# A change to a kernel

A Trainium2 kernel in Tile. Each change is traced through the code before it is run; then its result is given, and at the end why.

## The inputs

From the reference program:

~~~python
kernel_name = 'mk_adj_preln_d2_adj_512_d2737d'
def setup_inputs(seed: int = 0):
    np.random.seed(seed)
    _w = jnp.asarray
    def _rec_inputs():
        import jax
        import jax.numpy as jnp
        _gk = jax.random.key(seed)
        x = 7.22e-05 + 1 * jax.random.normal(jax.random.fold_in(_gk, 1), (64, 256, 512), jnp.float32)
        _a = jax.random.bernoulli(jax.random.fold_in(_gk, 2), 0.03125, (256, 256))
        _af = _a.astype(jnp.float32)
        adj = _af
        return x, adj
    x, adj = _rec_inputs()
    def _L0_gnn_setup():
        import jax, jax.numpy as jnp
        import numpy as np
        B, N, D = (8, 2048, 512)
        key = jax.random.key(seed)
        k1, k2, k3, k4, k5 = jax.random.split(key, 5)
        neuron_states = jax.random.normal(k1, (B, N, D), dtype=jnp.float32)
        adjacency = jax.random.randint(k2, (N, N), 0, 2).astype(jnp.float32)
        scale = 1.0 / np.sqrt(D)
        Wq = jax.random.normal(k3, (D, D), dtype=jnp.float32) * scale
        Wk = jax.random.normal(k4, (D, D), dtype=jnp.float32) * scale
        Wv = jax.random.normal(k5, (D, D), dtype=jnp.float32) * scale
        return {'neuron_states': neuron_states, 'adjacency': adjacency, 'Wq': Wq, 'Wk': Wk, 'Wv': Wv}
    _L0_gnn_all = _L0_gnn_setup()
    _L0_gnn_in = {k: v for k, v in _L0_gnn_all.items() if k in ('Wq', 'Wk', 'Wv', )}
    del _L0_gnn_all
    def _L1_gnn_setup():
        import jax, jax.numpy as jnp
        import numpy as np
        B, N, D, O = (8, 4096, 512, 512)
        key = jax.random.key(seed)
        k1, k2, k3, k4 = jax.random.split(key, 4)
        x = jax.random.normal(k1, (B, N, D), dtype=jnp.float32)
        adj = jax.random.uniform(k2, (N, N), dtype=jnp.float32)
        weight = jax.random.normal(k3, (D, O), dtype=jnp.float32) * 0.02
        bias = jax.random.normal(k4, (O,), dtype=jnp.float32) * 0.02
        return {'x': x, 'adj': adj, 'weight': weight, 'bias': bias}
    _L1_gnn_all = _L1_gnn_setup()
    _L1_gnn_in = {k: v for k, v in _L1_gnn_all.items() if k in ('weight', 'bias', )}
    del _L1_gnn_all
    return {
        "x": x,
        "adj": adj,
        "L0_gnn_Wq": _L0_gnn_in["Wq"],
        "L0_gnn_Wk": _L0_gnn_in["Wk"],
        "L0_gnn_Wv": _L0_gnn_in["Wv"],
        "L1_gnn_weight": _L1_gnn_in["weight"],
        "L1_gnn_bias": _L1_gnn_in["bias"],
    }
~~~

## The kernel

This version passes the check below.

~~~python
from contextlib import ExitStack
import concourse.bass as bass
import concourse.tile as tile
from concourse import mybir
from concourse.bass import ts
from concourse.masks import make_identity
from concourse._compat import with_exitstack
F32 = mybir.dt.float32
F32R = mybir.dt.float32r
I32 = mybir.dt.int32
AF = mybir.ActivationFunctionType
ALU = mybir.AluOpType
EngineType = mybir.EngineType
EPS = 1e-5
@with_exitstack
def kernel_body(
    ctx: ExitStack,
    tc: tile.TileContext,
    x: bass.AP,
    adj: bass.AP,
    wq: bass.AP,
    wk: bass.AP,
    wv: bass.AP,
    weight: bass.AP,
    bias: bass.AP,
    out: bass.AP,
):
    nc = tc.nc
    P = 128
    B, N, D = x.shape
    DC = D // P
    NC = N // P
    NB = 2
    TC = NB * NC
    T = NB * N
    NP = B // NB
    HD = D // 2
    HT_ = T // 2
    HC = DC // 2
    S = 32
    xs = x.rearrange("(i b) (c p) d -> i p b c d", b=NB, p=P)
    outs = out.rearrange("(i b) (c p) d -> i p b c d", b=NB, p=P)
    const = ctx.enter_context(tc.tile_pool(name="const", bufs=1))
    twice = ctx.enter_context(tc.tile_pool(name="twice", bufs=2))
    work = ctx.enter_context(tc.tile_pool(name="work", bufs=1))
    whole = ctx.enter_context(tc.tile_pool(name="whole", bufs=2))
    small = ctx.enter_context(tc.tile_pool(name="small", bufs=3))
    ps_m = ctx.enter_context(tc.tile_pool(name="ps_m", bufs=8, space=bass.MemoryType.PSUM))
    X, H, HL, G, V, R, H2, Y = ({} for _ in range(8))
    ring = [const.tile([P, NB, NC, D], F32, name=f"x_ring{n}") for n in range(5)]
    blocks = const.tile([P, TC, DC, P], F32, name="blocks")
    def load(i, queue=nc.sync):
        X[i] = ring[i % len(ring)]
        queue.dma_start(out=X[i], in_=xs[i])
    wq_sb = work.tile([P, DC, D], F32, tag="g", name="wq_sb")
    wk_sb = twice.tile([P, DC, D], F32, tag="v", name="wk_sb")
    wv_sb = work.tile([P, DC, D], F32, tag="h2", name="wv_sb")
    adj_sb = work.tile([P, NC, N], F32, tag="placed", name="adj_sb")
    w_sb = const.tile([P, DC, D], F32, name="w_sb")
    bias_bc = const.tile([P, D], F32, name="bias_bc")
    nc.scalar.dma_start(out=adj_sb, in_=adj.rearrange("(c p) n -> p c n", p=P))
    for e in range(DC):
        nc.sync.dma_start(out=wq_sb[:, e], in_=wq[e * P : (e + 1) * P, :])
        nc.scalar.dma_start(out=wk_sb[:, e], in_=wk[e * P : (e + 1) * P, :])
    load(0)
    ones = const.tile([P, 1], F32, name="ones")
    nc.gpsimd.memset(ones, 1.0)
    warm = const.tile([P, P], F32, name="warm")
    nc.gpsimd.memset(warm, 0.0)
    ident = const.tile([P, P], F32, name="ident")
    make_identity(nc, ident)
    def load_wv():
        nc.scalar.dma_start(out=wv_sb, in_=wv.rearrange("(c p) d -> p c d", p=P))
    def load_w_and_bias():
        nc.scalar.dma_start(out=w_sb, in_=weight.rearrange("(c p) d -> p c d", p=P))
        nc.scalar.dma_start(
            out=bias_bc, in_=bass.AP(tensor=bias.tensor, offset=bias.offset, ap=[[0, P], [1, D]])
        )
    def flat(t):
        return t.rearrange("p b c d -> p (b c) d")
    def right_blocks(w):
        return lambda j, k: w[:, j * HC : (j + 1) * HC, k * HD : (k + 1) * HD]
    def right_operands(b, t):
        sub = nc.vector.tensor_sub
        diff = t[3] if len(t) > 3 else b(0, 1)
        steps = [
            lambda: sub(t[1], b(1, 1), b(0, 1)),
            lambda: sub(diff, b(0, 1), b(0, 0)),
            lambda: sub(t[0], b(1, 1), diff),
            lambda: sub(t[2], b(1, 0), t[0]),
        ]
        return {1: b(0, 0), 2: b(1, 0), 3: b(1, 1), 4: t[2], 5: diff, 6: t[0], 7: t[1]}, steps
    def weight_operands(w, name):
        t = const.tile([P, 3, HC, HD], F32, name=f"{name}_t")
        return right_operands(right_blocks(w), [t[:, n] for n in range(3)])
    def run(steps):
        for step in steps:
            step()
    def left_blocks(at):
        return lambda i, j: at[:, j * HC : (j + 1) * HC, i]
    def left_factors(a, s):
        v = nc.vector
        steps = [
            lambda: v.tensor_sub(s[0], a(0, 0), a(1, 0)),
            lambda: v.tensor_add(a(1, 0), a(1, 0), a(1, 1)),
            lambda: v.tensor_sub(s[1], a(1, 0), a(0, 0)),
            lambda: v.tensor_sub(s[2], a(0, 1), s[1]),
        ]
        return {1: a(0, 0), 2: a(0, 1), 3: s[2], 4: a(1, 1), 5: a(1, 0), 6: s[1], 7: s[0]}, steps
    def left_operands(pool, at, tag, i):
        s = pool.tile([P, 3, HC, HT_], F32, tag=tag, name=f"{tag}_{i}")
        return left_factors(left_blocks(at), [s[:, n] for n in range(3)])
    def winograd_steps(product, take, early=False):
        bank_a = ps_m.tile([P, 512], F32, tag="pm", name="bank_a")
        bank_c = ps_m.tile([P, 512], F32, tag="pm", name="bank_c")
        bank_b = ps_m.tile([P, 512], F32, tag="pm", name="bank_b")
        order = [
            (bank_a, 1, True, 0, 0, True),
            (bank_c, 5, True, 1, 1, True),
            (bank_a, 6, False, 0, 1, True),
            (bank_c, 3, False, 0, 1, False),
            (bank_a, 7, False, 1, 1, False),
            (bank_b, 2, True, 0, 0, False),
            (bank_a, 4, False, 1, 0, True),
        ]
        if early:
            order.insert(1, order.pop(5))
        def step(bank, n, start, i, k, first):
            product(bank, n, start)
            take(i, k, bank, first)
        return [(lambda args=args: step(*args)) for args in order]
    def winograd(product, take, side={}, early=False):
        for at, step in enumerate(winograd_steps(product, take, early)):
            step()
            run(side.get(at, ()))
    def product_tokens_moving(left, right):
        def product(bank, n, start):
            for e in range(HC):
                for d in range(HC):
                    nc.tensor.matmul(
                        bank[:, e * HT_ : (e + 1) * HT_], right[n][:, d, ts(e, P)], left[n][:, d, :],
                        start=(start and e == 0 and d == 0), stop=(d == HC - 1),
                        skip_group_check=True,
                    )
        return product
    def product_weights_moving(left, right):
        def product(bank, n, start):
            for b in range(NB):
                for d in range(HC):
                    nc.tensor.matmul(
                        bank[:, b * HD : (b + 1) * HD], left[n][:, d, ts(b, P)], right[n][:, d, :],
                        start=(start and b == 0 and d == 0), stop=(d == HC - 1),
                        skip_group_check=True,
                    )
        return product
    def product_of_tokens(left, right):
        def product(bank, n, start):
            for b in range(NB):
                for d in range(HC):
                    nc.tensor.matmul(
                        bank[:, ts(b, P)], right[n][:, d, ts(b, P)], left[n][:, d, ts(b, P)],
                        start=(start and b == 0 and d == 0), stop=(d == HC - 1),
                        skip_group_check=True,
                    )
        return product
    def norm(src):
        st = small.tile([P, TC, 6], F32, tag="st", name="st")
        mv = small.tile([P, TC, 2], F32, tag="mv", name="mv")
        rs = small.tile([P, TC], F32, tag="rs", name="rs")
        nb = small.tile([P, TC], F32, tag="nb", name="nb")
        def chunk(c):
            nc.vector.bn_stats(st[:, c, :], src[:, c, :])
            nc.vector.bn_aggr(mv[:, c, :], st[:, c, :])
        def root():
            nc.vector.tensor_scalar(rs, mv[:, :, 1], 0.0, EPS, op0=ALU.max, op1=ALU.add)
            nc.scalar.activation(rs, rs, AF.Sqrt)
        def end():
            nc.vector.reciprocal(rs, rs)
            nc.vector.scalar_tensor_tensor(nb, mv[:, :, 0], -1.0, rs, op0=ALU.mult, op1=ALU.mult)
        def relu(dst, c):
            nc.scalar.activation(
                dst, src[:, c, :], AF.Relu, bias=nb[:, c : c + 1], scale=rs[:, c : c + 1]
            )
        return [(lambda c=c: chunk(c)) for c in range(TC)], root, end, relu
    def norm_by_scalar(src, scratch):
        sm = small.tile([P, TC], F32, tag="sm", name="sm")
        sq = small.tile([P, TC], F32, tag="sq", name="sq")
        rs = small.tile([P, TC], F32, tag="rs", name="rs")
        nb = small.tile([P, TC], F32, tag="nb", name="nb")
        def total(c):
            nc.scalar.activation(scratch[:, c, :], src[:, c, :], AF.Copy, accum_out=sm[:, c : c + 1])
        def mean():
            nc.vector.tensor_single_scalar(sm, sm, -1.0 / D, op=ALU.mult)
        def square(c):
            nc.scalar.activation(
                scratch[:, c, :], src[:, c, :], AF.Square, bias=sm[:, c : c + 1],
                accum_out=sq[:, c : c + 1],
            )
        def root():
            nc.vector.tensor_scalar(sq, sq, 0.0, EPS * D, op0=ALU.max, op1=ALU.add)
            nc.scalar.activation(rs, sq, AF.Sqrt, scale=1.0 / D)
        def end():
            nc.vector.reciprocal(rs, rs)
            nc.vector.tensor_tensor(nb, sm, rs, ALU.mult)
        def relu(c):
            nc.scalar.activation(
                scratch[:, c, :], src[:, c, :], AF.Relu, bias=nb[:, c : c + 1], scale=rs[:, c : c + 1]
            )
        def each(f):
            return [(lambda c=c: f(c)) for c in range(TC)]
        return each(total), mean, each(square), root, end, each(relu)
    def ln0(i):
        if i == 0:
            H[i] = blocks.rearrange("p c d e -> p c (d e)")
        else:
            H[i] = work.tile([P, TC, D], F32, tag="hy", name=f"h_{i}")
        h = H[i]
        chunks, root, end, relu = norm(flat(X[i]))
        return chunks, root, end, [(lambda c=c: relu(h[:, c, :], c)) for c in range(TC)]
    def ln0_by_scalar(i):
        H[i] = work.tile([P, TC, D], F32, tag="hy", name=f"h_{i}")
        return norm_by_scalar(flat(X[i]), H[i])
    def new_ht(i):
        return twice.tile([P, DC, NC, NB * P], F32, tag="ht", name=f"ht_{i}")
    def transposes_by_matmul(i):
        h, ht = H.pop(i), new_ht(i)
        for d in range(DC):
            pt = ps_m.tile([P, T], F32, tag="pm", name="pt")
            for half in range(NC):
                for b in range(NB):
                    nc.tensor.transpose(
                        pt[:, ts(half * NB + b, P)], h[:, b * NC + half, ts(d, P)], ident
                    )
            nc.scalar.copy(ht[:, d].rearrange("p h t -> p (h t)"), pt)
        HL[i], sums = left_operands(twice, ht, "hs", i)
        return sums
    def place_blocks(i):
        h = H.pop(i)
        hv = h.rearrange("p c (d e) -> p c d e", e=P)
        for j in range(P // S):
            for k in range(P // S):
                nc.sync.dma_start(
                    out=blocks[ts(j, S), :, :, ts(k, S)], in_=hv[ts(k, S), :, :, ts(j, S)]
                )
    def transpose_blocks(i):
        ht = new_ht(i)
        by_half = blocks.rearrange("p (b h) d n -> p b h d n", b=NB)
        def step(d, half):
            nc.vector.transpose(
                ht[:, d, half].rearrange("p (b n) -> p b n", b=NB), by_half[:, :, half, d]
            )
        HL[i], sums = left_operands(twice, ht, "hs", i)
        return [(lambda d=d, k=k: step(d, k)) for d in range(DC) for k in range(NC)], sums
    def project_g(i, side={}):
        g = work.tile([P, DC, NC, HT_], F32, tag="g", name=f"g_{i}")
        def take(t, k, bank, first):
            dst = g[:, k * HC : (k + 1) * HC, t, :]
            src = bank.rearrange("p (e t) -> p e t", e=HC)
            if first:
                nc.scalar.copy(dst, src)
            else:
                nc.vector.tensor_add(dst, src, dst)
        winograd(product_tokens_moving(HL[i], m_right), take, side)
        G[i] = g
    def spare_blocks():
        room = blocks.rearrange("p c d e -> p (c d e)")
        return [room[:, ts(n, 512)].rearrange("p (a b) -> p a b", a=2) for n in range(3)]
    def g_operands(i, room=None):
        g = G[i]
        if room is None:
            t = work.tile([P, 3, HC, HT_], F32, tag="ys", name=f"gt_{i}")
            room = [t[:, n] for n in range(3)]
        G[i], steps = right_operands(lambda j, k: g[:, j * HC : (j + 1) * HC, k], room)
        return steps
    def v_products(i):
        V[i] = twice.tile([P, NB, NC, D], F32, tag="v", name=f"v_{i}")
        def take(t, k, bank, first):
            dst = V[i][:, :, t, k * HD : (k + 1) * HD]
            src = bank.rearrange("p (b e) -> p b e", b=NB)
            if first:
                nc.scalar.copy(dst, src)
            else:
                nc.vector.tensor_add(dst, src, dst)
        return product_weights_moving(HL[i], wv_right), take
    def project_v(i, side={}):
        winograd(*v_products(i), side)
    def scores(i, side={}, by_matmul=False):
        left, right = HL.pop(i), G.pop(i)
        rel = work.tile([P, NB, NC, N], F32, tag="rel", name=f"rel_{i}")
        placed = work.tile([P, NB, NC, NC, P], F32, tag="placed", name=f"placed_{i}")
        turned = work.tile([P, NB, NC, NC, P], F32, tag="turned", name=f"turned_{i}")
        rn = small.tile([P, NB, NC], F32, tag="rn", name="rn")
        R[i] = turned, rel
        def take(t, k, bank, first):
            dst = rel[:, :, k, ts(t, P)]
            src = bank[:, :HT_].rearrange("p (b m) -> p b m", b=NB)
            if first:
                nc.scalar.copy(dst, src)
            else:
                nc.vector.tensor_add(dst, src, dst)
        def mask(k):
            nc.vector.tensor_mul(
                rel[:, :, k], rel[:, :, k], adjt_sb[:, k : k + 1, :].to_broadcast([P, NB, N])
            )
        def square_sum(b, k):
            nc.scalar.activation(
                placed[:, b, k].rearrange("p t n -> p (t n)"), rel[:, b, k], AF.Square,
                accum_out=rn[:, b, k : k + 1],
            )
        def root():
            nc.scalar.activation(rn, rn, AF.Sqrt)
        def inverse():
            nc.vector.reciprocal(rn, rn)
        def scale(b, k):
            nc.scalar.activation(rel[:, b, k], rel[:, b, k], AF.Copy, scale=rn[:, b, k : k + 1])
        def place():
            rv = rel.rearrange("p b k (t m) -> p (b k t) m", m=P)
            pv = placed.rearrange("p b k t n -> p (b k t) n")
            for j in range(P // S):
                for k in range(P // S):
                    nc.sync.dma_start(out=pv[ts(j, S), :, ts(k, S)], in_=rv[ts(k, S), :, ts(j, S)])
        def turn(b, k):
            nc.vector.transpose(turned[:, b, :, k], placed[:, b, k])
        def each(f):
            return [(lambda b=b, k=k: f(b, k)) for k in range(NC) for b in range(NB)]
        def turn_at_once():
            for b in range(NB):
                pt = ps_m.tile([P, T], F32, tag="pm", name="pr")
                for t in range(NC):
                    for k in range(NC):
                        nc.tensor.transpose(
                            pt[:, ts(t * NC + k, P)], rel[:, b, k, ts(t, P)], ident
                        )
                nc.scalar.copy(turned[:, b].rearrange("p t k n -> p (t k n)"), pt)
        winograd(product_of_tokens(left, right), take, side)
        if by_matmul:
            masks = [lambda: mask(0), lambda: mask(1)]
            return masks, each(square_sum), root, inverse, rn, turn_at_once
        return (
            [lambda: mask(0), lambda: mask(1)], each(square_sum), root, inverse, each(scale), place,
            each(turn),
        )
    def attend(i, side={}, scale=None):
        rel, v, xt = R.pop(i)[0], flat(V.pop(i)), flat(X[i])
        for b in range(NB):
            for n in range(NC):
                c = b * NC + n
                pm = ps_m.tile([P, 512], F32, tag="pm", name="pu")
                for m in range(NC):
                    nc.tensor.matmul(
                        pm[:, :D], rel[:, b, m, n], v[:, b * NC + m, :],
                        start=(m == 0), stop=(m == NC - 1),
                    )
                if scale is None:
                    nc.vector.tensor_add(xt[:, c, :], pm[:, :D], xt[:, c, :])
                else:
                    nc.vector.scalar_tensor_tensor(
                        xt[:, c, :], pm[:, :D], scale[:, b, n : n + 1], xt[:, c, :],
                        op0=ALU.mult, op1=ALU.add,
                    )
                run(side.get(c, ()))
    def attend_operands(i):
        turned, rel = R.pop(i)
        v, t = V.pop(i), spare_blocks()
        room = rel.rearrange("p b k m -> p (b k m)")
        left, left_steps = left_factors(
            lambda n, m: turned[:, :, m, n],
            [room[:, ts(j, HT_)].rearrange("p (b n) -> p b n", b=NB) for j in range(3)],
        )
        right, right_steps = right_operands(
            lambda m, k: v[:, :, m, ts(k, HD)], t
        )
        R[i] = left, right
        return right_steps, left_steps
    def attend_and_v(i, side):
        xt, (left, right) = X[i], R.pop(i)
        def product(bank, n, start):
            for b in range(NB):
                nc.tensor.matmul(
                    bank[:, ts(b, HD)], left[n][:, b], right[n][:, b],
                    start=(start and b == 0), stop=True, skip_group_check=True,
                )
        def take(t, k, bank, first):
            dst = xt[:, :, t, ts(k, HD)]
            nc.vector.tensor_add(dst, bank.rearrange("p (b e) -> p b e", b=NB), dst)
        both = zip(winograd_steps(product, take), winograd_steps(*v_products(i + 1)))
        for at, (step, v_step) in enumerate(both):
            step()
            v_step()
            run(side.get(at, ()))
    def ln1(i, exact):
        xt = flat(X[i])
        chunks, root, end, relu = norm(xt)
        H2[i] = work.tile([P, 2, TC, D], F32R if exact else F32, tag="h2", name=f"h2_{i}")
        dst, whole_h = H2[i], {}
        if not exact:
            H2[i] = dst[:, 0]
        def relu_bias(c):
            if exact:
                whole_h[c] = whole.tile([P, D], F32, tag="h2c", name="h2c")
            relu(whole_h[c] if exact else dst[:, 0, c, :], c)
            nc.gpsimd.tensor_tensor(xt[:, c, :], xt[:, c, :], bias_bc, ALU.add)
        def upper(c):
            if exact:
                nc.scalar.copy(dst[:, 0, c, :], whole_h[c])
        def lower(c):
            if exact:
                nc.vector.tensor_sub(dst[:, 1, c, :], whole_h[c], dst[:, 0, c, :].bitcast(F32))
        def each(f):
            return [(lambda c=c: f(c)) for c in range(TC)]
        return chunks, root, end, each(relu_bias), each(upper), each(lower)
    def gather(i, exact, side={}):
        h2 = H2.pop(i)
        if exact:
            terms = [(h2[:, s], adjt_r[:, m, :], m) for m in range(NC) for s in range(2)]
        else:
            terms = [(h2, adjt_sb[:, m, :], m) for m in range(NC)]
        y = work.tile([P, DC, NC, NB, P], F32, tag="hy", name=f"yt_{i}")
        for b in range(NB):
            for d0 in range(0, DC, 2):
                pm = ps_m.tile([P, 2, N], F32, tag="pm", name="py")
                for d in range(2):
                    for n, (left, right, m) in enumerate(terms):
                        nc.tensor.matmul(
                            pm[:, d, :], left[:, b * NC + m, ts(d0 + d, P)], right,
                            start=(n == 0), stop=(n == len(terms) - 1),
                        )
                nc.scalar.copy(
                    y[:, d0 : d0 + 2, :, b, :], pm.rearrange("p d (h n) -> p d h n", h=NC)
                )
                run(side.get(b * 2 + d0 // 2, ()))
        Y[i], steps = left_operands(work, y.rearrange("p d h b n -> p d h (b n)"), "ys", i)
        return steps
    def mix(i, side={}, early=False):
        xt = X.pop(i)
        last, taken = i + 1 == NP, set()
        def take(t, k, bank, first):
            block = (slice(None), slice(None), t, slice(k * HD, (k + 1) * HD))
            nc.vector.tensor_add(xt[block], bank.rearrange("p (b e) -> p b e", b=NB), xt[block])
            if last and ((t, k) in taken or (t, k) == (1, 0)):
                nc.sync.dma_start(out=outs[i][block], in_=xt[block])
            taken.add((t, k))
        winograd(product_weights_moving(Y.pop(i), w_right), take, side, early)
        if not last:
            nc.gpsimd.dma_start(out=outs[i], in_=xt)
    def by_slot(*works):
        side = {}
        for work_items in works:
            for n, items in work_items.items():
                side[n] = side.get(n, []) + list(items)
        return side
    def layer_1(parts):
        root, end, relus, uppers, lowers = parts
        return {
            0: [root, end, relus[0], relus[1]],
            1: [uppers[0], uppers[1]],
            2: [lowers[0], relus[2], lowers[1], relus[3]],
            3: [uppers[2], uppers[3]],
            4: [lowers[2]],
            5: [lowers[3]],
        }
    def before_pairs():
        root_table = small.tile([P, 1], F32, tag="rt", name="root_table")
        nc.scalar.activation(root_table, ones, AF.Sqrt)
        pz = ps_m.tile([P, 512], F32, tag="pm", name="pz")
        for _ in range(8):
            nc.tensor.matmul(pz[:, :P], warm, warm, start=True, stop=True)
        m_left, left_steps = left_operands(
            work, wq_sb.rearrange("p c (h n) -> p c h n", h=NC), "ys", "m"
        )
        wk_t = work.tile([P, 4, HC, HD], F32, tag="hy", name="wk_t")
        m_factors, right_steps = right_operands(right_blocks(wk_sb), [wk_t[:, n] for n in range(4)])
        low = work.tile([P, NC * N], I32, tag="rel", name="low")
        stats, root, end, relus = ln0(0)
        def look():
            nc.vector.tensor_single_scalar(
                low, adj_sb.rearrange("p c n -> p (c n)").bitcast(I32), 0xFFF, op=ALU.bitwise_and
            )
            nc.vector.tensor_reduce(low_max, low, axis=mybir.AxisListType.X, op=ALU.max)
            pf = ps_m.tile([P, 512], F32, tag="pm", name="pf")
            nc.tensor.matmul(pf[0:1, 0:1], low_max, ones, start=True, stop=True)
            nc.vector.tensor_copy(low_any, pf[0:1, 0:1])
        def transpose_adj():
            pt = ps_m.tile([P, 512], F32, tag="pm", name="pta")
            for m in range(NC):
                for n in range(NC):
                    nc.tensor.transpose(
                        pt[:, m * N + n * P : m * N + (n + 1) * P], adj_sb[:, n, ts(m, P)], ident
                    )
            nc.scalar.copy(adjt_sb, pt[:, : NC * N].rearrange("p (m n) -> p m n", m=NC))
        def transpose_wv():
            for d in range(DC):
                pt = ps_m.tile([P, 512], F32, tag="pm", name="ptw")
                for e in range(DC):
                    nc.tensor.transpose(pt[:, ts(e, P)], wv_sb[:, e, ts(d, P)], ident)
                if d < HC:
                    nc.scalar.copy(wvt_sb[:, d, :], pt[:, :D])
                else:
                    nc.vector.tensor_copy(wvt_sb[:, d, :], pt[:, :D])
        def take(t, k, bank, first):
            dst = m_sb[:, t * HC : (t + 1) * HC, k * HD : (k + 1) * HD]
            src = bank.rearrange("p (c e) -> p c e", c=HC)
            if first:
                nc.scalar.copy(dst, src)
            else:
                nc.vector.tensor_add(dst, src, dst)
        look()
        transpose_adj()
        run([right_steps[1], left_steps[0], left_steps[1]])
        winograd(product_weights_moving(m_left, m_factors), take, {
            0: [load_wv],
            1: [left_steps[2], right_steps[2]],
            2: stats[0:2] + [lambda: load(1, nc.scalar)],
            3: [left_steps[3]] + stats[2:4] + [root, right_steps[0], lambda: load(2, nc.scalar)],
            4: [end] + relus + [right_steps[3]],
            5: m_steps[0:3] + [transpose_wv],
            6: m_steps[3:4],
        }, early=True)
    adjt_sb = const.tile([P, NC, N], F32, name="adjt_sb")
    adjt_r = const.tile([P, NC, N], F32R, name="adjt_r")
    low_max = const.tile([P, 1], F32, name="low_max")
    low_any = const.tile([1, 1], I32, name="low_any")
    m_sb = const.tile([P, DC, D], F32, name="m_sb")
    wvt_sb = const.tile([P, DC, D], F32, name="wvt_sb")
    m_right, m_steps = weight_operands(m_sb, "m")
    wv_right, wv_steps = weight_operands(wvt_sb, "wv")
    w_right, w_steps = weight_operands(w_sb, "w")
    in_order = {EngineType.PE, EngineType.DVE, EngineType.Activation}
    with tc.manual_schedule(engines=in_order):
        before_pairs()
    inexact = nc.values_load(low_any[0:1, 0:1], min_val=0, max_val=P * 0xFFF)
    assert NP > 5
    def pairs(exact):
        with tc.manual_schedule(engines=in_order):
            sums = first_pairs(exact)
            for i in range(1, NP - 3):
                if i + 4 < NP:
                    load(i + 4)
                sums = steady(i, exact, sums)
            last_pairs(exact, sums)
    def first_pairs(exact):
        sums = transposes_by_matmul(0)
        stats, root, end, relus = ln0(1)
        run(sums)
        project_g(0, {
            0: stats[0:1] + [lambda: load(3, nc.scalar)],
            1: stats[1:2] + [lambda: load(4, nc.scalar)],
            2: stats[2:4] + [root, load_w_and_bias], 3: [end] + relus,
            4: wv_steps[0:2], 5: wv_steps[2:3], 6: wv_steps[3:4],
        })
        place_blocks(1)
        turned1, sums1 = transpose_blocks(1)
        gs = g_operands(0)
        stats, root, end, relus = ln0(2)
        project_v(0, {
            0: gs[0:2], 1: gs[2:3] + stats[0:1], 2: gs[3:4] + stats[1:2], 3: stats[2:3],
            4: stats[3:4] + [root], 5: [end], 6: turned1[0:2],
        })
        masks, squares, norm_root, inverse, scales, place, turns = scores(0, {
            0: turned1[2:4], 1: turned1[4:6], 2: turned1[6:8], 3: relus[0:1] + sums1[0:1],
            4: relus[1:2] + sums1[1:2], 5: relus[2:3], 6: relus[3:4],
        })
        place_blocks(2)
        stats, root, end, relus = ln0(3)
        project_g(1, {
            0: sums1[2:4] + masks[0:1], 1: masks[1:2] + squares[0:2] + stats[0:1],
            2: squares[2:4] + stats[1:2], 3: [norm_root] + stats[2:3],
            4: [inverse] + scales + [place] + stats[3:4] + [root], 5: [end] + w_steps[0:1],
            6: w_steps[1:4],
        })
        gs = g_operands(1)
        turned2, sums2 = transpose_blocks(2)
        project_v(1, {
            0: gs[0:2], 1: gs[2:3] + turned2[0:2], 2: gs[3:4] + turned2[2:4] + relus[0:2],
            3: turned2[4:6] + relus[2:4], 4: turned2[6:8], 5: turns[0:2], 6: turns[2:4],
        })
        place_blocks(3)
        masks, squares, norm_root, inverse, scales, place, turns = scores(1, {
            0: sums2[0:1], 1: sums2[1:2], 2: sums2[2:3], 6: sums2[3:4],
        })
        stats, *parts = ln1(0, exact)
        attend(0, by_slot({c: [stats[c]] for c in range(TC)}, {
            0: masks[0:1], 1: masks[1:2] + squares[0:2], 2: squares[2:4] + [norm_root],
        }))
        turned3, sums3 = transpose_blocks(3)
        if exact:
            nc.vector.tensor_copy(adjt_r, adjt_sb)
        project_g(2, by_slot(layer_1(parts), {
            1: [inverse], 3: scales + [place], 4: turned3[0:1], 5: turned3[1:2], 6: turned3[2:4],
        }))
        v_steps, rel_steps = attend_operands(1)
        y_steps = gather(0, exact, {0: turned3[4:6], 1: turned3[6:7], 2: turned3[7:8]})
        run(y_steps[0:2])
        mix(0, {
            0: y_steps[2:3], 1: y_steps[3:4] + v_steps[0:1], 2: v_steps[1:2], 3: v_steps[2:4],
            4: turns, 5: rel_steps,
        })
        return sums3
    def steady(i, exact, sums):
        gs = g_operands(i + 1)
        totals, mean, row_squares, root0, end0, relus0 = ln0_by_scalar(i + 3)
        stats, root, end, relus, uppers, lowers = ln1(i, exact)
        halves = [stats[b * NC + t] for t in range(NC) for b in range(NB)]
        attend_and_v(i, {
            0: totals[0:2], 1: totals[2:4] + [mean], 2: row_squares[0:2] + gs[0:2],
            3: row_squares[2:4] + [root0, end0] + gs[2:3], 4: relus0[0:2] + gs[3:4] + sums[0:1],
            5: relus0[2:4] + sums[1:3], 6: sums[3:4] + halves[0:2],
        })
        place_blocks(i + 3)
        masks, squares, norm_root, inverse, scales, place, turns = scores(i + 1, {
            0: halves[2:3], 1: halves[3:4] + [root], 2: [end], 3: relus[0:1],
            4: relus[1:2], 5: uppers[0:1], 6: uppers[1:2],
        })
        turned, sums = transpose_blocks(i + 3)
        project_g(i + 2, {
            0: masks[0:1] + lowers[0:1] + relus[2:3],
            1: masks[1:2] + lowers[1:2] + relus[3:4],
            2: uppers[2:4] + squares[0:2],
            3: lowers[2:3] + squares[2:4] + [norm_root],
            4: lowers[3:4] + [inverse] + scales + [place],
            5: turned[0:3],
            6: turned[3:8],
        })
        v_steps, rel_steps = attend_operands(i + 1)
        y_steps = gather(i, exact, {n: v_steps[n : n + 1] for n in range(4)})
        run(y_steps[0:2])
        mix(i, {0: y_steps[2:3], 1: y_steps[3:4], 4: turns, 5: rel_steps})
        return sums
    def last_pairs(exact, sums):
        a, b, c = NP - 3, NP - 2, NP - 1
        gs = g_operands(b)
        stats, root, end, relus, uppers, lowers = ln1(a, exact)
        halves = [stats[e * NC + t] for t in range(NC) for e in range(NB)]
        attend_and_v(a, {
            1: sums[0:1], 2: gs[0:2], 3: gs[2:3], 4: gs[3:4], 5: sums[1:2], 6: halves[0:2],
        })
        masks, squares, norm_root, inverse, scales, place, turns = scores(b, {
            0: halves[2:3], 1: halves[3:4] + [root], 2: [end], 3: relus[0:1],
            4: relus[1:2], 5: uppers[0:1], 6: uppers[1:2] + sums[2:4],
        })
        project_g(c, {
            0: masks[0:1] + lowers[0:1] + relus[2:3],
            1: masks[1:2] + lowers[1:2] + relus[3:4],
            2: uppers[2:4] + squares[0:2],
            3: lowers[2:3] + squares[2:4] + [norm_root],
            4: lowers[3:4] + [inverse] + scales + [place],
        })
        y_steps = gather(a, exact)
        gs = g_operands(c, spare_blocks())
        project_v(c, {
            0: gs[0:1], 1: gs[1:2], 2: gs[2:3] + y_steps[0:1], 3: gs[3:4], 4: y_steps[1:2],
            5: y_steps[2:4], 6: turns,
        })
        masks, squares, norm_root, inverse, rn, turn_at_once = scores(c, by_matmul=True)
        stats, *parts = ln1(b, exact)
        attend(b, by_slot({n: [stats[n]] for n in range(TC)}, {
            1: masks[0:1], 2: masks[1:2] + squares[0:2], 3: squares[2:4],
        }))
        mix(a, by_slot({0: [norm_root, inverse]}, layer_1(parts)))
        turn_at_once()
        y_steps = gather(b, exact)
        stats, *parts = ln1(c, exact)
        attend(c, {0: [stats[0], y_steps[0]], 1: [stats[1], y_steps[1]], 2: [stats[2]], 3: [stats[3]]}, rn)
        mix(b, by_slot({0: y_steps[2:3], 1: y_steps[3:4]}, layer_1(parts)))
        y_steps = gather(c, exact)
        run(y_steps[0:2])
        mix(c, {0: y_steps[2:4]})
    first = dict(X), H[0]
    with tc.If(inexact < 1) as either:
        pairs(True)
    X.update(first[0])
    H[0] = first[1]
    with either.Else():
        pairs(False)
_INS = ["x", "adj", "L0_gnn_Wq", "L0_gnn_Wk", "L0_gnn_Wv", "L1_gnn_weight", "L1_gnn_bias"]
_OUTS = [((64, 256, 512), "float32")]
def kernel(**inputs):
    import numpy as _np
    import concourse.bacc as _bacc
    import concourse.tile as _tile
    from concourse import mybir as _mybir
    from concourse.bass_utils import run_bass_kernel_spmd as _run
    nc = _bacc.Bacc("TRN2", target_bir_lowering=False, num_devices=1)
    arrays, args = {}, []
    for name in _INS:
        a = _np.ascontiguousarray(inputs[name])
        arrays[f"in_{name}_dram"] = a
        args.append(nc.dram_tensor(f"in_{name}_dram", a.shape, _mybir.dt.from_np(a.dtype), kind="ExternalInput").ap())
    for i, (shape, dtype) in enumerate(_OUTS):
        dt = _mybir.dt.from_np(_np.dtype(dtype))
        args.append(nc.dram_tensor(f"out_{i}_dram", shape, dt, kind="ExternalOutput").ap())
    with _tile.TileContext(nc) as tc:
        kernel_body(tc, *args)
    r = _run(nc, [arrays], core_ids=[0])
    got = tuple(r.results[0][f"out_{i}_dram"] for i in range(len(_OUTS)))
    return got[0]
~~~

## The check

Each version is built for the chip and then run in the instruction-level simulator with its race detector on. The run must end, and the outputs must be finite and agree with the reference within bounds. A version can fail by a data race, a semaphore race, a deadlock, NaN or inf, wrong values, a read of memory that it has not written, or a refusal by the build. The simulator fills memory that was never written with NaN and refuses most reads of bytes that still belong to an earlier tile. Tile gives a tile its slot at its first write; tiles of one tag take their slots in the order in which the code first writes them, while other ready work may be reordered; a deadlock over slots is found when the kernel is built.

## Change 1, to the kernel above

~~~diff
--- before.py
+++ after.py
@@ -46,7 +46,7 @@
     whole = ctx.enter_context(tc.tile_pool(name="whole", bufs=2))
     small = ctx.enter_context(tc.tile_pool(name="small", bufs=3))
     ps_m = ctx.enter_context(tc.tile_pool(name="ps_m", bufs=8, space=bass.MemoryType.PSUM))
-    X, H, HL, G, V, R, H2, Y = ({} for _ in range(8))
+    X, H, HL, G, V, R, H2, Y, HL2, Y2 = ({} for _ in range(10))
     ring = [const.tile([P, NB, NC, D], F32, name=f"x_ring{n}") for n in range(5)]
     blocks = const.tile([P, TC, DC, P], F32, name="blocks")
     def load(i, queue=nc.sync):
@@ -93,6 +93,11 @@
     def weight_operands(w, name):
         t = const.tile([P, 3, HC, HD], F32, name=f"{name}_t")
         return right_operands(right_blocks(w), [t[:, n] for n in range(3)])
+    def second_right(factor, name):
+        t = const.tile([P, 4, P], F32, name=f"{name}_t")
+        return right_operands(lambda j, k: factor[:, j, ts(k, P)], [t[:, n] for n in range(4)])
+    def second_left(factor, room):
+        return left_factors(lambda i, j: factor[:, j, ts(i, P)], [room[:, n] for n in range(4)])
     def run(steps):
         for step in steps:
             step()
@@ -100,13 +105,14 @@
         return lambda i, j: at[:, j * HC : (j + 1) * HC, i]
     def left_factors(a, s):
         v = nc.vector
+        total = s[3] if len(s) > 3 else a(1, 0)
         steps = [
             lambda: v.tensor_sub(s[0], a(0, 0), a(1, 0)),
-            lambda: v.tensor_add(a(1, 0), a(1, 0), a(1, 1)),
-            lambda: v.tensor_sub(s[1], a(1, 0), a(0, 0)),
+            lambda: v.tensor_add(total, a(1, 0), a(1, 1)),
+            lambda: v.tensor_sub(s[1], total, a(0, 0)),
             lambda: v.tensor_sub(s[2], a(0, 1), s[1]),
         ]
-        return {1: a(0, 0), 2: a(0, 1), 3: s[2], 4: a(1, 1), 5: a(1, 0), 6: s[1], 7: s[0]}, steps
+        return {1: a(0, 0), 2: a(0, 1), 3: s[2], 4: a(1, 1), 5: total, 6: s[1], 7: s[0]}, steps
     def left_operands(pool, at, tag, i):
         s = pool.tile([P, 3, HC, HT_], F32, tag=tag, name=f"{tag}_{i}")
         return left_factors(left_blocks(at), [s[:, n] for n in range(3)])
@@ -129,8 +135,43 @@
             product(bank, n, start)
             take(i, k, bank, first)
         return [(lambda args=args: step(*args)) for args in order]
+    def second_level(matmul, add):
+        bank = ps_m.tile([P, 512], F32, tag="pm", name="bank_d")
+        at_a, at_b, at_c = (bank[:, ts(r, P)] for r in range(3))
+        def group_1():
+            matmul(at_a, 1, True)
+            matmul(at_c, 5, False)
+            add(0, 0, at_a)
+            add(1, 1, at_c)
+        def group_2():
+            matmul(at_a, 6, False)
+            matmul(at_c, 3, False)
+            add(0, 1, at_a)
+        def group_3():
+            matmul(at_a, 7, False)
+            matmul(at_b, 2, False)
+            add(1, 1, at_a)
+            add(0, None, bank[:, P : 3 * P])
+        def group_4():
+            matmul(at_a, 4, False)
+            add(1, 0, at_a)
+        return group_1, group_2, group_3, group_4
+    def two_level_steps(product, take, matmul, add, spacer):
+        one, five, six, three, seven, _, four = winograd_steps(product, take)
+        groups = second_level(matmul, add)
+        return [
+            lambda: run([one]),
+            lambda: run([five]),
+            lambda: run([six, groups[0]]),
+            lambda: run([three, groups[1]]),
+            lambda: run([seven, groups[2]]),
+            lambda: run([spacer, groups[3]] if spacer else [groups[3]]),
+            lambda: run([four]),
+        ]
     def winograd(product, take, side={}, early=False):
-        for at, step in enumerate(winograd_steps(product, take, early)):
+        run_steps(winograd_steps(product, take, early), side)
+    def run_steps(steps, side):
+        for at, step in enumerate(steps):
             step()
             run(side.get(at, ()))
     def product_tokens_moving(left, right):
@@ -234,6 +275,10 @@
             nc.scalar.copy(ht[:, d].rearrange("p h t -> p (h t)"), pt)
         HL[i], sums = left_operands(twice, ht, "hs", i)
         return sums
+    def second_of_h(i):
+        room = work.tile([P, 4, P], F32, tag="hs2", name=f"hs2_{i}")
+        HL2[i], steps = second_left(HL[i][2], room)
+        return steps
     def place_blocks(i):
         h = H.pop(i)
         hv = h.rearrange("p c (d e) -> p c d e", e=P)
@@ -251,7 +296,7 @@
             )
         HL[i], sums = left_operands(twice, ht, "hs", i)
         return [(lambda d=d, k=k: step(d, k)) for d in range(DC) for k in range(NC)], sums
-    def project_g(i, side={}):
+    def project_g(i, side={}, second=False, spacer=None):
         g = work.tile([P, DC, NC, HT_], F32, tag="g", name=f"g_{i}")
         def take(t, k, bank, first):
             dst = g[:, k * HC : (k + 1) * HC, t, :]
@@ -260,7 +305,21 @@
                 nc.scalar.copy(dst, src)
             else:
                 nc.vector.tensor_add(dst, src, dst)
-        winograd(product_tokens_moving(HL[i], m_right), take, side)
+        product = product_tokens_moving(HL[i], m_right)
+        if not second:
+            winograd(product, take, side)
+        else:
+            def matmul(out, n, start):
+                nc.tensor.matmul(
+                    out, m_second[n], HL2[i][n], start=start, stop=True, skip_group_check=True
+                )
+            def add(t, k, sums):
+                if k is None:
+                    dst, sums = g[:, 0:HC, 0, ts(t, P)], sums.rearrange("p (e t) -> p e t", e=HC)
+                else:
+                    dst = g[:, k, 0, ts(t, P)]
+                nc.vector.tensor_add(dst, sums, dst)
+            run_steps(two_level_steps(product, take, matmul, add, spacer), side)
         G[i] = g
     def spare_blocks():
         room = blocks.rearrange("p c d e -> p (c d e)")
@@ -284,6 +343,17 @@
         return product_weights_moving(HL[i], wv_right), take
     def project_v(i, side={}):
         winograd(*v_products(i), side)
+    def second_weights_moving(left, right, x):
+        def matmul(out, n, start):
+            nc.tensor.matmul(out, left[n], right[n], start=start, stop=True, skip_group_check=True)
+        def add(b, k, sums):
+            dst = x[:, b, 0, 0:HD] if k is None else x[:, b, 0, ts(k, P)]
+            nc.vector.tensor_add(dst, sums, dst)
+        return matmul, add
+    def v_steps_by_two_levels(i):
+        products = v_products(i)
+        second = second_weights_moving(HL2.pop(i), wv_second, V[i])
+        return two_level_steps(*products, *second, None)
     def scores(i, side={}, by_matmul=False):
         left, right = HL.pop(i), G.pop(i)
         rel = work.tile([P, NB, NC, N], F32, tag="rel", name=f"rel_{i}")
@@ -372,7 +442,7 @@
         )
         R[i] = left, right
         return right_steps, left_steps
-    def attend_and_v(i, side):
+    def attend_steps(i):
         xt, (left, right) = X[i], R.pop(i)
         def product(bank, n, start):
             for b in range(NB):
@@ -383,9 +453,11 @@
         def take(t, k, bank, first):
             dst = xt[:, :, t, ts(k, HD)]
             nc.vector.tensor_add(dst, bank.rearrange("p (b e) -> p b e", b=NB), dst)
-        both = zip(winograd_steps(product, take), winograd_steps(*v_products(i + 1)))
-        for at, (step, v_step) in enumerate(both):
-            step()
+        return winograd_steps(product, take)
+    def attend_and_v(i, first_done, steps, side):
+        for at, (step, v_step) in enumerate(zip(steps, v_steps_by_two_levels(i + 1))):
+            if at or not first_done:
+                step()
             v_step()
             run(side.get(at, ()))
     def ln1(i, exact):
@@ -409,29 +481,35 @@
         def each(f):
             return [(lambda c=c: f(c)) for c in range(TC)]
         return chunks, root, end, each(relu_bias), each(upper), each(lower)
-    def gather(i, exact, side={}):
+    def gather_steps(i, exact):
         h2 = H2.pop(i)
         if exact:
             terms = [(h2[:, s], adjt_r[:, m, :], m) for m in range(NC) for s in range(2)]
         else:
             terms = [(h2, adjt_sb[:, m, :], m) for m in range(NC)]
         y = work.tile([P, DC, NC, NB, P], F32, tag="hy", name=f"yt_{i}")
-        for b in range(NB):
-            for d0 in range(0, DC, 2):
-                pm = ps_m.tile([P, 2, N], F32, tag="pm", name="py")
-                for d in range(2):
-                    for n, (left, right, m) in enumerate(terms):
-                        nc.tensor.matmul(
-                            pm[:, d, :], left[:, b * NC + m, ts(d0 + d, P)], right,
-                            start=(n == 0), stop=(n == len(terms) - 1),
-                        )
-                nc.scalar.copy(
-                    y[:, d0 : d0 + 2, :, b, :], pm.rearrange("p d (h n) -> p d h n", h=NC)
-                )
-                run(side.get(b * 2 + d0 // 2, ()))
-        Y[i], steps = left_operands(work, y.rearrange("p d h b n -> p d h (b n)"), "ys", i)
+        def step(b, d0):
+            pm = ps_m.tile([P, 2, N], F32, tag="pm", name="py")
+            for d in range(2):
+                for n, (left, right, m) in enumerate(terms):
+                    nc.tensor.matmul(
+                        pm[:, d, :], left[:, b * NC + m, ts(d0 + d, P)], right,
+                        start=(n == 0), stop=(n == len(terms) - 1),
+                    )
+            nc.scalar.copy(
+                y[:, d0 : d0 + 2, :, b, :], pm.rearrange("p d (h n) -> p d h n", h=NC)
+            )
+        Y[i], sums = left_operands(work, y.rearrange("p d h b n -> p d h (b n)"), "ys", i)
+        return [(lambda b=b, d0=d0: step(b, d0)) for b in range(NB) for d0 in range(0, DC, 2)], sums
+    def gather(i, exact, side={}):
+        steps, sums = gather_steps(i, exact)
+        run_steps(steps, side)
+        return sums
+    def second_of_y(i):
+        room = work.tile([P, 4, P], F32, tag="ys2", name=f"ys2_{i}")
+        Y2[i], steps = second_left(Y[i][2], room)
         return steps
-    def mix(i, side={}, early=False):
+    def mix(i, side={}, early=False, spacer=None):
         xt = X.pop(i)
         last, taken = i + 1 == NP, set()
         def take(t, k, bank, first):
@@ -440,7 +518,12 @@
             if last and ((t, k) in taken or (t, k) == (1, 0)):
                 nc.sync.dma_start(out=outs[i][block], in_=xt[block])
             taken.add((t, k))
-        winograd(product_weights_moving(Y.pop(i), w_right), take, side, early)
+        product = product_weights_moving(Y.pop(i), w_right)
+        if i in Y2:
+            second = second_weights_moving(Y2.pop(i), w_second, xt)
+            run_steps(two_level_steps(product, take, *second, spacer), side)
+        else:
+            winograd(product, take, side, early)
         if not last:
             nc.gpsimd.dma_start(out=outs[i], in_=xt)
     def by_slot(*works):
@@ -525,6 +608,9 @@
     m_right, m_steps = weight_operands(m_sb, "m")
     wv_right, wv_steps = weight_operands(wvt_sb, "wv")
     w_right, w_steps = weight_operands(w_sb, "w")
+    m_second, m_second_steps = second_right(m_right[2], "m2")
+    wv_second, wv_second_steps = second_right(wv_right[2], "wv2")
+    w_second, w_second_steps = second_right(w_right[2], "w2")
     in_order = {EngineType.PE, EngineType.DVE, EngineType.Activation}
     with tc.manual_schedule(engines=in_order):
         before_pairs()
@@ -533,11 +619,12 @@
     def pairs(exact):
         with tc.manual_schedule(engines=in_order):
             sums = first_pairs(exact)
+            attends, late = attend_steps(1), []
             for i in range(1, NP - 3):
                 if i + 4 < NP:
                     load(i + 4)
-                sums = steady(i, exact, sums)
-            last_pairs(exact, sums)
+                sums, attends, late = steady(i, exact, sums, attends, late, first_done=i > 1)
+            last_pairs(exact, sums, attends, late)
     def first_pairs(exact):
         sums = transposes_by_matmul(0)
         stats, root, end, relus = ln0(1)
@@ -572,11 +659,12 @@
         turned2, sums2 = transpose_blocks(2)
         project_v(1, {
             0: gs[0:2], 1: gs[2:3] + turned2[0:2], 2: gs[3:4] + turned2[2:4] + relus[0:2],
-            3: turned2[4:6] + relus[2:4], 4: turned2[6:8], 5: turns[0:2], 6: turns[2:4],
+            3: turned2[4:6] + relus[2:4], 4: turned2[6:8] + wv_second_steps,
+            5: m_second_steps + turns[0:2], 6: turns[2:4],
         })
         place_blocks(3)
         masks, squares, norm_root, inverse, scales, place, turns = scores(1, {
-            0: sums2[0:1], 1: sums2[1:2], 2: sums2[2:3], 6: sums2[3:4],
+            0: sums2[0:1], 1: sums2[1:2], 2: sums2[2:3], 6: sums2[3:4] + w_second_steps,
         })
         stats, *parts = ln1(0, exact)
         attend(0, by_slot({c: [stats[c]] for c in range(TC)}, {
@@ -589,49 +677,57 @@
             1: [inverse], 3: scales + [place], 4: turned3[0:1], 5: turned3[1:2], 6: turned3[2:4],
         }))
         v_steps, rel_steps = attend_operands(1)
+        h_second = second_of_h(2)
         y_steps = gather(0, exact, {0: turned3[4:6], 1: turned3[6:7], 2: turned3[7:8]})
         run(y_steps[0:2])
         mix(0, {
             0: y_steps[2:3], 1: y_steps[3:4] + v_steps[0:1], 2: v_steps[1:2], 3: v_steps[2:4],
-            4: turns, 5: rel_steps,
+            4: turns, 5: rel_steps, 6: h_second,
         })
         return sums3
-    def steady(i, exact, sums):
+    def steady(i, exact, sums, attends, late, first_done):
         gs = g_operands(i + 1)
         totals, mean, row_squares, root0, end0, relus0 = ln0_by_scalar(i + 3)
         stats, root, end, relus, uppers, lowers = ln1(i, exact)
         halves = [stats[b * NC + t] for t in range(NC) for b in range(NB)]
-        attend_and_v(i, {
-            0: totals[0:2], 1: totals[2:4] + [mean], 2: row_squares[0:2] + gs[0:2],
-            3: row_squares[2:4] + [root0, end0] + gs[2:3], 4: relus0[0:2] + gs[3:4] + sums[0:1],
-            5: relus0[2:4] + sums[1:3], 6: sums[3:4] + halves[0:2],
+        attend_and_v(i, first_done, attends, {
+            0: late[0:3] + totals[0:2], 1: late[3:4] + totals[2:4] + [mean] + sums[0:1],
+            2: row_squares[0:2] + sums[1:3], 3: row_squares[2:4] + [root0, end0] + sums[3:4],
+            4: relus0[0:2] + gs[0:1], 5: relus0[2:4] + gs[1:3], 6: gs[3:4] + halves[0:1],
         })
         place_blocks(i + 3)
+        h_second = second_of_h(i + 2)
         masks, squares, norm_root, inverse, scales, place, turns = scores(i + 1, {
-            0: halves[2:3], 1: halves[3:4] + [root], 2: [end], 3: relus[0:1],
-            4: relus[1:2], 5: uppers[0:1], 6: uppers[1:2],
+            0: halves[1:2], 1: halves[2:3], 2: halves[3:4], 3: [root], 4: [end] + relus[0:1],
+            5: relus[1:2], 6: uppers[0:2] + h_second,
         })
         turned, sums = transpose_blocks(i + 3)
+        y_products, y_steps = gather_steps(i, exact)
         project_g(i + 2, {
             0: masks[0:1] + lowers[0:1] + relus[2:3],
             1: masks[1:2] + lowers[1:2] + relus[3:4],
-            2: uppers[2:4] + squares[0:2],
-            3: lowers[2:3] + squares[2:4] + [norm_root],
-            4: lowers[3:4] + [inverse] + scales + [place],
-            5: turned[0:3],
-            6: turned[3:8],
-        })
+            2: uppers[2:4] + squares[0:2] + turned[0:2],
+            3: lowers[2:3] + squares[2:4] + [norm_root] + turned[2:4],
+            4: lowers[3:4] + [inverse] + scales + [place] + turned[4:5],
+            5: turned[5:8],
+        }, second=True, spacer=y_products[0])
         v_steps, rel_steps = attend_operands(i + 1)
-        y_steps = gather(i, exact, {n: v_steps[n : n + 1] for n in range(4)})
+        run_steps(y_products[1:], {0: v_steps[0:1], 1: v_steps[1:2]})
         run(y_steps[0:2])
-        mix(i, {0: y_steps[2:3], 1: y_steps[3:4], 4: turns, 5: rel_steps})
-        return sums
-    def last_pairs(exact, sums):
+        y_second = second_of_y(i)
+        attends = attend_steps(i + 1)
+        mix(i, {
+            0: y_steps[2:3], 1: y_steps[3:4] + y_second[0:2], 2: y_second[2:4],
+            4: turns, 5: rel_steps[0:2],
+        }, spacer=attends[0])
+        return sums, attends, v_steps[2:3] + rel_steps[2:4] + v_steps[3:4]
+    def last_pairs(exact, sums, attends, late):
         a, b, c = NP - 3, NP - 2, NP - 1
         gs = g_operands(b)
         stats, root, end, relus, uppers, lowers = ln1(a, exact)
         halves = [stats[e * NC + t] for t in range(NC) for e in range(NB)]
-        attend_and_v(a, {
+        run(late)
+        attend_and_v(a, True, attends, {
             1: sums[0:1], 2: gs[0:2], 3: gs[2:3], 4: gs[3:4], 5: sums[1:2], 6: halves[0:2],
         })
         masks, squares, norm_root, inverse, scales, place, turns = scores(b, {
~~~

### Trace

1. Hunks in order.
- `HL2`, `Y2`: new Python dicts.
- `second_right`, `second_left`: const tiles `[P,4,P]`, and four slices of a room tile.
- `left_factors`: optional fourth temporary `total`.
- `second_level`, `two_level_steps`, `run_steps`: one new PSUM tile `bank_d` (tag `pm`); product 2 and its `bank_b` step are dropped.
- `second_of_h`, `second_of_y`: work tags `hs2`, `ys2`.
- `project_g`, `v_steps_by_two_levels`, `mix`: use the second level.
- `attend_steps`: the attend product is split, and its first step moves into the previous `mix` as a spacer.
- `gather_steps`: the first gather step moves into `project_g`.
- `m_second`, `wv_second`, `w_second`: three const tiles.
- `first_pairs`, `steady`, `last_pairs`: steps move between slots, and `late` is carried over.

2. Algebra of `second_level`. `at_a` holds P1, then P1+P6, then P1+P6+P7, then all of those plus P4. `at_c` holds P5, then P5+P3. `at_b` holds P2. The adds give C00=P1+P2, C11=P5+(P1+P6+P7), C01=(P1+P6)+(P5+P3) and C10=P1+P6+P7+P4. This is the outer schedule's formula. `bank[:, P : 3 * P]` puts `at_b` at k=0 and `at_c` at k=1, as `add(0, None, ...)` expects.

3. Do the flags suit one bank? `matmul(at_a, 1, True)` clears the whole bank's written bits. By the Trainium skill's PSUM page, a matmul without the first flag overwrites where the bit is clear and adds where it is set. So `matmul(at_c, 5, False)` and `matmul(at_b, 2, False)` overwrite, and later writes to `at_a` and `at_c` add. No second start occurs in the bank. DVE reads of `at_a` and PE writes to the same tile are tracked accesses of one tensor, which Tile serializes by bank.

4. Shapes. `HL[i][2]` is `ht[:, 2:4, 0]`, `[P,2,256]`, with batch in 128-column halves. Thus `factor[:, j, ts(i,P)]` is contraction chunk j, batch i. In `project_g`, `m_second[n]` is stationary, so the output is features by tokens, and `g[:, k, 0, ts(t,P)]` matches. For `v` and `mix` the token factor is stationary, so the output is tokens by features; `x[:, b, 0, ts(k,P)]` lies in the outer (0,0) block. Each DVE add has one PSUM input and one SBUF input, which is legal.

5. Are raw factors destroyed? The outer `left_factors` changes only a(1,0) and `right_operands` only b(0,1). Entry 2 is a(0,1) or b(1,0), both untouched. Inner factors use `s[3]` and `t[3]`, so nothing is changed in place there. The other callers pass three temporaries and keep `total = a(1, 0)`.

6. Destination initialised before the inner adds? `one` copies bank_a into block (0,0) of `g` or `V` at step 0; `groups[0]` comes at step 2. In `mix`, `xt` already holds data.

7. `hs2` for i=1. `h_second` for pair 2 runs in `mix(0)` slot 6, and `HL2.pop(2)` is read by `attend_and_v(1)`. Then `second_of_h(3)` writes in `scores(2)` slot 6, after those reads, and `project_g(3)` reads it. At i=NP-4=28, `HL2[30]` is written, and `attend_and_v(29)` pops it. One slot suffices: each tile's readers precede the next first write in code.

8. `ys2` in `mix(i)`: `y_second[0:2]` at slot 1 precede group_1 (needs the total) at step 2; `y_second[2:4]` at slot 2 precede group_2 (needs s1, s2) at step 3. Outer s1 is written at slot 0 for product 6 at step 2, and outer s2 at slot 1 for product 3 at step 3. Each value is written before it is read.

9. Is the attend spacer too early? It runs at step 5 of `mix(i)`, after slot 4's `turns` wrote `turned`. Product 1 reads a(0,0) and b(0,0), which neither `rel_steps[0:2]` nor `v_steps[0:2]` changes. Product 5 needs `rel_steps[1]` and `v_steps[1]`, both emitted by then.

Next trip, `late[0:3]` at slot 0 is `v_steps[2]`, `rel_steps[2]`, `rel_steps[3]`: t0, s1, s2. Product 6 is at step 2 and product 3 at step 3. `late[3]` (t2) is at slot 1; product 4 is at step 6. For i=1, `late` is empty because `mix(0)` ran every step, and `first_done=False` runs step 0. In `last_pairs`, `run(late)` comes first, with attend_operands(29) matching a=29.

10. Could the spare room in `blocks` clash? All eight `turned` steps are emitted by `project_g` slot 5; `v_steps` write `blocks` afterwards. The late writes and attend's reads come before the next `place_blocks`. Tile tracks these as overlaps on one tile.

11. The gather spacer reads h2 chunks 0 and 1: `uppers[0:2]` are in `scores`, `lowers[0]` and `lowers[1]` in slots 0 and 1. The rest of gather follows `lowers[3]` at slot 4. `hy`: `h_{i+3}` is last read by `place_blocks`, before yt's first write. `whole` has two slots: relus 2 and 3 each come after lowers 0 and 1.

12. Other moved steps. `sums` now sit in slots 1–3 in order, before `h_second` and `project_g`. `gs` ends in slot 6, before `scores`. `halves[3]` at slot 2 precedes `root` at slot 3, then `end` before `relus[0]`. Two `ht` and two `hs` tiles live at most.

13. PSUM slots. `bank_b` is created but never written under two levels; a slot is given at first write, so it takes none. The attend bank_a lives from `mix` through attend step 6, with v bank_a, attend bank_c, v bank_c, `bank_d` and attend bank_b first written meanwhile: six of eight. No first write needs a release that stands later in program order.

14. Space in bytes per partition. Const: ring 40960, blocks 8192, w_sb 8192, m_sb and wvt_sb 16384, three weight temporaries 18432, adjt pair 4096, bias 2048, warm and ident 1024: 99328. Twice: 2×(8192+8192+6144)=45056. Work: g 8192, h2 16384, placed 4096, hy 8192, ys 6144, rel 4096, turned 4096: 51200. Whole: 4096. That is 199680. Small tiles, reading the padding as 32 bytes per partition: 960, plus 96 in const: 200736.

New: 3×2048+2×2048=10240, giving 210976. The Trainium skill's SBUF page leaves about 208 KiB, 212992. About 1,800 bytes remain. A coarser padding of the small tiles would exceed it, so this is the tightest place, but the sum fits on that reading.

15. Const tiles written in `first_pairs`: `wv_second_steps` and `m_second_steps` in `project_v(1)`, `w_second_steps` in `scores(1)`, all before steady(1), in each branch. Dicts are emptied by pops, so `pairs(False)` starts clean.

16. Weighing. No certain fault appears. The riskiest new access is attend's early product 1, closed by `4: turns` ahead of the step-5 spacer. The remaining doubt is the 2 KiB of SBUF headroom. A pass is expected.

Verdict before the run: it passes the check (chance of passing: 82 in 100).

### Result

The version passed the check. It also gave the right result on a Trainium2 chip.

## Why change 1 passed

A near version read memory that it had not written, or went out of bounds:

~~~text
RuntimeError: Attempt to read data for sbuf tensor ys2_1_1304 (id: 117) accessed memory that's uninitialized
~~~

From that version to this one (the hunks that bear on the fault; 6 others are left out):

~~~diff
--- before.py
+++ after.py
@@ -106,11 +106,12 @@
     def left_factors(a, s):
         v = nc.vector
+        total = s[3] if len(s) > 3 else a(1, 0)
         steps = [
             lambda: v.tensor_sub(s[0], a(0, 0), a(1, 0)),
-            lambda: v.tensor_add(a(1, 0), a(1, 0), a(1, 1)),
-            lambda: v.tensor_sub(s[1], a(1, 0), a(0, 0)),
+            lambda: v.tensor_add(total, a(1, 0), a(1, 1)),
+            lambda: v.tensor_sub(s[1], total, a(0, 0)),
             lambda: v.tensor_sub(s[2], a(0, 1), s[1]),
         ]
-        return {1: a(0, 0), 2: a(0, 1), 3: s[2], 4: a(1, 1), 5: a(1, 0), 6: s[1], 7: s[0]}, steps
+        return {1: a(0, 0), 2: a(0, 1), 3: s[2], 4: a(1, 1), 5: total, 6: s[1], 7: s[0]}, steps
     def left_operands(pool, at, tag, i):
         s = pool.tile([P, 3, HC, HT_], F32, tag=tag, name=f"{tag}_{i}")
@@ -161,8 +162,8 @@
         return [
             lambda: run([one]),
-            lambda: run([five, groups[0]]),
-            lambda: run([six, groups[1]]),
-            lambda: run([three, groups[2]]),
-            lambda: run([seven]),
+            lambda: run([five]),
+            lambda: run([six, groups[0]]),
+            lambda: run([three, groups[1]]),
+            lambda: run([seven, groups[2]]),
             lambda: run([spacer, groups[3]] if spacer else [groups[3]]),
             lambda: run([four]),
@@ -712,19 +713,19 @@
         }, second=True, spacer=y_products[0])
         v_steps, rel_steps = attend_operands(i + 1)
-        run(v_steps[0:2])
-        run_steps(y_products[1:], {0: v_steps[2:3], 1: v_steps[3:4]})
+        run_steps(y_products[1:], {0: v_steps[0:1], 1: v_steps[1:2]})
         run(y_steps[0:2])
         y_second = second_of_y(i)
         attends = attend_steps(i + 1)
         mix(i, {
-            0: y_steps[2:3], 1: y_steps[3:4], 2: y_second[0:2], 3: y_second[2:4],
-            4: turns, 5: rel_steps,
+            0: y_steps[2:3], 1: y_steps[3:4] + y_second[0:2], 2: y_second[2:4],
+            4: turns, 5: rel_steps[0:2],
         }, spacer=attends[0])
-        return sums, attends
-    def last_pairs(exact, sums, attends):
+        return sums, attends, v_steps[2:3] + rel_steps[2:4] + v_steps[3:4]
+    def last_pairs(exact, sums, attends, late):
         a, b, c = NP - 3, NP - 2, NP - 1
         gs = g_operands(b)
         stats, root, end, relus, uppers, lowers = ln1(a, exact)
         halves = [stats[e * NC + t] for t in range(NC) for e in range(NB)]
+        run(late)
         attend_and_v(a, True, attends, {
             1: sums[0:1], 2: gs[0:2], 3: gs[2:3], 4: gs[3:4], 5: sums[1:2], 6: halves[0:2],
~~~

The easiest place to break is the `ys2` operands in `mix(i)`, since they are built inside the product schedule that reads them. `two_level_steps` runs `groups[0]` after `six`, `groups[1]` after `three` and `groups[2]` after `seven`, and a slot's side work follows its step. `1: y_steps[3:4] + y_second[0:2]` therefore writes `total` before group_1 at step 2, and `2: y_second[2:4]` writes `s[1]` and `s[2]` before group_2 at step 3. That order comes from the code.

The near version paired `six` with `groups[1]` at step 2 but put `y_second[2:4]` in slot 3. Its `matmul(at_a, 6, False)` and `matmul(at_c, 3, False)` stand before the steps that write `s[1]` and `s[2]`. The message names `ys2_1_1304`, so the read is in `mix(1)`, the first mix with a second level; likely product 6, which comes first. Group_1 at step 1 also preceded its sum, but read the old `a(1, 0)`, bytes already written, so stale rather than uninitialized.

The separate `total` also keeps `HL[i][2]` whole for product 2 in `scores`; the in-place sum would have changed it.

The trace in hindsight. Step 8 decided it: it placed `y_second[0:2]` at slot 1 and `y_second[2:4]` at slot 2 against steps 2 and 3, exactly what the near version got wrong. Step 5 covered the in-place sum. The tight sum in step 14 recounts to 210976 bytes against about 212,800, leaving about 1,800, and its doubt about padding is settled by the build. The chip run gave the right result, so the early attend product of step 9 and the flags of step 3 held there too. No step rested on left-out lines.

To carry over. When operand sums are built in the side slots of a schedule that also consumes them, write down for each factor the slot of its writing step and the step of its first matmul, and recheck both whenever the product groups shift.
